# A change to a kernel

A Trainium2 kernel in raw Bass. Each change is traced through the code before it is run; then its result is given, and at the end why.

## The inputs

From the reference program:

~~~python
kernel_name = 'mk_lm_tower_d1_tok_ids1024_r4_052157'
~~~

The reference program's inputs, by name, type and shape:

~~~text
x: int32 [2, 2048]
L0_tok_tok_emb: float32 [50257, 256]
L0_tok_pos_emb: float32 [5000, 256]
L0_tok_W_in: float32 [4, 1024, 256]
L0_tok_conv_w: float32 [4, 512, 1, 4]
L0_tok_conv_b: float32 [4, 512]
L0_tok_W_B: float32 [4, 64, 512]
L0_tok_W_C: float32 [4, 512, 64]
L0_tok_D_vec: float32 [4, 512]
L0_tok_W_out: float32 [4, 256, 512]
L0_tok_ln_g: float32 [4, 256]
L0_tok_ln_b: float32 [4, 256]
L0_attn_w_kv_down: float32 [256, 128]
L0_attn_w_kv_up: float32 [128, 2048]
L0_attn_w_q: float32 [256, 1024]
L0_attn_w_out: float32 [1024, 256]
L0_ffn_Wr: float32 [256, 8]
L0_ffn_br: float32 [8]
L0_ffn_W_up: float32 [4, 256, 682]
L0_ffn_b_up: float32 [4, 682]
L0_ffn_W_down: float32 [8, 682, 256]
L0_ffn_b_down: float32 [8, 256]
~~~

## The kernel

This version passes the check below. Parts that the changes do not touch are left out, as marked.

~~~python
from contextlib import ExitStack
import concourse.bass as bass
from concourse import mybir
P = 128
F32 = mybir.dt.float32
F32R = mybir.dt.float32r
BF16 = mybir.dt.bfloat16
F16 = mybir.dt.float16
I32 = mybir.dt.int32
U32 = mybir.dt.uint32
ALU = mybir.AluOpType
ACT = mybir.ActivationFunctionType
# ... lines 13 to 15 left out
    def __init__(self, sem, per_round, before=0):
        self.sem, self.per_round, self.start = sem, per_round, per_round - before
    def at(self, rnd, count):
        return (rnd + 1) * self.per_round + count
def build_token_mixer(nc, d, h_out):
    B, T = d["x"].shape[1], d["x"].shape[2] * P
    _, L, KC, TWO_INNER = d["w_in"].shape
# ... lines 23 to 29 left out
    ROUNDS = T // BLK
# ... lines 31 to 39 left out
    with ExitStack() as ctx:
        def sb(name, shape, dt=F32):
            return ctx.enter_context(nc.sbuf_tensor(name, shape, dt))
        def sem(name):
            return ctx.enter_context(nc.semaphore(name))
        def event(name, per_round, before=0):
# ... lines 46 to 60 left out
        ids = sb("tm_ids", [P, B, ROUNDS * TB], I32)
        ids_now = sb("tm_ids_now", [P, B * TB], I32)
# ... lines 63 to 65 left out
        done = [sb(f"tm_done{b}", [P, TB, D]) for b in range(B)]
# ... lines 67 to 94 left out
        gather_begun = sem("tm_gather_begun")
# ... lines 96 to 131 left out
        def _(sp):
            for ev in stored:
                sp.sem_inc(ev.sem, ev.start)
            def load_positions(rnd):
                sp.dma_start(pos[:], d["pos_emb"][bass.ds(rnd * BLK, BLK), :]
                             .rearrange("(t p) n -> p t n", p=P)).then_inc(pos_in, 16)
            def store(rnd, u):
# ... lines 139 to 141 left out
                sp.dma_start(h_out[bass.ds(block_of * BLK + b * T, BLK), :].rearrange("(t p) n -> p t n", p=P),
                             done[b][:]).then_inc(stored[b].sem, 16)
            sp.dma_start(ids[:], d["x"]).then_inc(ids_in, 16)
# ... lines 145 to 164 left out
        def _(pool):
            for ev in (rstd_ready, y_ready, scaled, rows_ready):
                pool.sem_inc(ev.sem, ev.start)
            def gather(rnd):
                pool.tensor_copy(ids_now[:].rearrange("p (b t) -> p b t", b=B),
                                 ids[:, :, bass.ds(rnd * TB, TB)]).then_inc(ids_staged, 1)
                pool.wait_ge(ids_staged, rnd + 1)
                pool.sem_inc(gather_begun, 1)
                for i in range(B * TB):
                    pool.indirect_dma_start(
                        out=emb[:, i, :], out_offset=None, in_=d["tok_emb"],
                        in_offset=bass.IndirectOffsetOnAxis(ap=ids_now[:, i:i + 1], axis=0),
                    ).then_inc(emb_in, 16)
# ... lines 178 to 184 left out
            gather(0)
# ... lines 186 to 204 left out
            def unit(rnd, u, first, last):
# ... lines 206 to 212 left out
                if u == 1 and not last:
                    pool.wait_ge(emb_added.sem, emb_added.at(rnd, 2))
                    gather(rnd + 1)
# ... lines 216 to 436 left out
class Steps:
    def __init__(self, sem, per_unit, apart=0):
        self.sem, self.per_unit, self.apart = sem, per_unit, apart
    @property
    def start(self):
        return 2 * self.per_unit + self.apart
    def done(self, unit, count=None):
        return self.apart + (unit + 2) * self.per_unit + (self.per_unit if count is None else count)
def build_latent(nc, d, rows_in, x_t, c_t):
    TOKENS, D = rows_in.shape
# ... lines 447 to 451 left out
    with ExitStack() as ctx:
        def sb(name, shape, dt=F32):
            return ctx.enter_context(nc.sbuf_tensor(name, shape, dt))
        def sem(name):
            return ctx.enter_context(nc.semaphore(name))
# ... lines 457 to 472 left out
        stat_step = Steps(sem("la_stat_step"), 2 * TB + 1)
        aggregation_begun = sem("la_aggregation_begun")
        rstd_ready = Steps(sem("la_rstd_ready"), 1)
        z_ready = Steps(sem("la_z_ready"), TB, PAR * TB)
        turned_full = Steps(sem("la_turned_full"), KC, PAR * KC)
        x_ready = Steps(sem("la_x_ready"), KC)
        latent_full = Steps(sem("la_latent_full"), 1)
        c_ready = Steps(sem("la_c_ready"), 1)
        block = ctx.enter_context(nc.Block())
        @block.sync
        def _(sp):
            sp.dma_start(w_down[:], d["w_kv_down"].rearrange("(k p) r -> p k r", p=P)).then_inc(w_down_in, 16)
            with sp.Fori(0, GROUPS // PAR) as rnd:
                for i in range(PAR):
                    g = rnd * PAR + i
                    sp.wait_ge(z_ready.sem, z_ready.done(g - PAR))
                    sp.dma_start(rows[i][:], rows_in[bass.ds(g * GRP, GRP), :]
# ... lines 490 to 532 left out
        def _(pe):
# ... lines 534 to 537 left out
            with pe.Fori(0, GROUPS // PAR) as rnd:
                for i in range(PAR):
# ... lines 540 to 547 left out
                    if i % BANKS == BANKS - 1:
                        for j in range(i + 1 - BANKS, i + 1):
# ... lines 550 to 552 left out
                            for k in range(KC):
                                mm = pe.matmul(latent[j % BANKS][:], w_down[:, k, :],
                                               x_t[:, k, bass.ds(g * GRP, GRP)], start=(k == 0), stop=(k == KC - 1))
                            mm.then_inc(latent_full.sem, 1)
        @block.scalar
        def _(act):
            act.sem_inc(x_ready.sem, x_ready.start)
            act.sem_inc(c_ready.sem, c_ready.start)
            with act.Fori(0, GROUPS // PAR) as rnd:
                for i in range(PAR):
                    g = rnd * PAR + i
                    for k in range(KC):
                        act.wait_ge(turned_full.sem, turned_full.done(g, k + 1))
                        act.activation(x_t[:, k, bass.ds(g * GRP, GRP)], turned[i % BANKS][k][:],
                                       ACT.Copy).then_inc(x_ready.sem, 1)
                    if i % BANKS == BANKS - 1:
                        for j in range(i + 1 - BANKS, i + 1):
                            g = rnd * PAR + j
                            act.wait_ge(latent_full.sem, latent_full.done(g))
                            act.activation(c_t[:, bass.ds(g * GRP, GRP)], latent[j % BANKS][:],
                                           ACT.Copy).then_inc(c_ready.sem, 1)
def build_attention(nc, d, x_t, c_t, o_t, sums):
    TOKENS = c_t.shape[1]
    B = 2
# ... lines 577 to 597 left out
    with ExitStack() as ctx:
        def sb(name, shape, dt=F32):
            return ctx.enter_context(nc.sbuf_tensor(name, shape, dt))
        def psum(name, shape):
            return ctx.enter_context(nc.psum_tensor(name, shape, F32))
        def sem(name):
            return ctx.enter_context(nc.semaphore(name))
        def steps(name, per_unit, apart=0):
            return Steps(sem(name), per_unit, apart)
# ... lines 607 to 713 left out
        def _(sp):
            def load_qk(pair):
                one = bass.ds(pair, 1)
                sp.dma_start(w_q[:], d["w_q"][one].rearrange("a p k n -> (a p) k n")).then_inc(w_qk_in, 16)
                sp.dma_start(w_k[:], d["w_k"][one].rearrange("a p n -> (a p) n")).then_inc(w_qk_in, 16)
            def load_v(pair):
                sp.dma_start(w_v[:], d["w_v"][bass.ds(pair, 1)].rearrange("a p n -> (a p) n")).then_inc(w_v_in, 16)
            def store(g, hh, rnd):
                b, h = hh // 2, hh % 2
                for qb in range(NQB):
# ... lines 724 to 726 left out
                    sp.dma_start(o_t[bass.ds(rnd * P + h * HD, HD), cols], o_sb[i][0:HD, :]).then_inc(o_stored[i], 16)
                    sp.dma_start(sums[bass.ds(rnd * 2 + h, 1), cols], o_sb[i][HD:HD + 1, :]).then_inc(o_stored[i], 16)
# ... lines 729 to 1034 left out
def build_router(nc, d, o_t, sums, h_in, h_rows, x_rows, probs):
    FEAT, TOKENS = o_t.shape
    D = h_in.shape[1]
    KC, FC = D // P, FEAT // P
    E = d["w_r"].shape[2]
# ... lines 1040 to 1046 left out
    ROUNDS = (GROUPS - 2) // PAR
    LANDED, STORED = 48, 32
    with ExitStack() as ctx:
        def sb(name, shape, dt=F32):
            return ctx.enter_context(nc.sbuf_tensor(name, shape, dt))
        def psum(name, shape):
            return ctx.enter_context(nc.psum_tensor(name, shape, F32))
        def sem(name):
            return ctx.enter_context(nc.semaphore(name))
# ... lines 1056 to 1091 left out
        inverted = Steps(sem("ro_inverted"), 1)
        inv_hi = Steps(sem("ro_inv_hi"), 1)
        inv_lo = Steps(sem("ro_inv_lo"), 1)
        inv_spread = Steps(sem("ro_inv_spread"), FC)
        scaled = Steps(sem("ro_scaled"), FC)
        y_full = Steps(sem("ro_y_full"), TB // 2)
        h_ready = Steps(sem("ro_h_ready"), TB // 2)
        stat_step = Steps(sem("ro_stat_step"), 2 * TB + 1)
        rstd_ready = Steps(sem("ro_rstd_ready"), 1)
        z_ready = Steps(sem("ro_z_ready"), TB)
        z_turned = Steps(sem("ro_z_turned"), KC)
        z_t_ready = Steps(sem("ro_z_t_ready"), KC)
        logits_full = Steps(sem("ro_logits_full"), 1)
        soft_step = Steps(sem("ro_soft_step"), 6)
        exps_ready = Steps(sem("ro_exps_ready"), 1)
# ... lines 1107 to 1116 left out
        def _(sp):
# ... lines 1118 to 1122 left out
            with sp.Fori(0, GROUPS // PAR) as rnd:
                for i in range(PAR):
                    g = rnd * PAR + i
                    sp.wait_ge(scaled.sem, scaled.done(g - PAR))
                    sp.dma_start(sum_rows[i][:], sums[:, bass.ds(g * GRP, GRP)]).then_inc(loaded[i], 16)
                    sp.dma_start(o_slab[i][:], o_t.rearrange("(c p) t -> p c t", p=P)
                                 [:, :, bass.ds(g * GRP, GRP)]).then_inc(loaded[i], 16)
                    sp.wait_ge(h_ready.sem, h_ready.done(g - PAR))
                    sp.dma_start(rows[i][:], h_in[bass.ds(g * GRP, GRP), :]
# ... lines 1132 to 1155 left out
        def _(dve):
# ... lines 1157 to 1194 left out
            def softmax(g, i):
# ... lines 1196 to 1209 left out
                dve.tensor_tensor(probs[:, bass.ds(g * TB, TB), :], exps[i][:],
# ... lines 1211 to 1284 left out
        def _(act):
# ... lines 1286 to 1297 left out
            def turn(g, i, k, now, after, before):
# ... lines 1299 to 1308 left out
                if now:
                    act.wait_ge(h_ready.sem, h_ready.done(g))
                    act.dma_start(h_rows[bass.ds(g * GRP, GRP), :].rearrange("(t p) n -> p t n", p=P),
                                  h_new[i][:]).then_inc(stored[i], 16)
                    act.wait_ge(z_ready.sem, z_ready.done(g))
                    act.dma_start(x_rows[bass.ds(g * GRP, GRP), :].rearrange("(t p) n -> p t n", p=P),
                                  z_hat[i][:]).then_inc(stored[i], 16)
            run(act, turn)
def build_choice(nc, probs, n_chosen, slot_ids, slot_gates):
    _, TILES, E = probs.shape
    HALF = TILES // 2
    assert HALF * E == P
    SC = n_chosen // P
# ... lines 1322 to 1324 left out
    with ExitStack() as ctx:
        def sb(name, shape, dt=F32):
            return ctx.enter_context(nc.sbuf_tensor(name, shape, dt))
        def psum(name, shape):
            return ctx.enter_context(nc.psum_tensor(name, shape, F32))
        def sem(name):
            return ctx.enter_context(nc.semaphore(name))
# ... lines 1332 to 1334 left out
        dist = sb("ch_dist", [P, P], I32)
        dist_mod = sb("ch_dist_mod", [P, P], I32)
# ... lines 1337 to 1339 left out
        slot_cols = sb("ch_slot_cols", [P, TILES * E, SC])
        cand_bits = sb("ch_cand_bits", [P, STEPS, 3], I32)
# ... lines 1342 to 1345 left out
        thr = sb("ch_thr", [P, 1], I32)
        cand = sb("ch_cand", [P, 3], I32)
# ... lines 1348 to 1350 left out
        digit_bits = sb("ch_digit_bits", [P, 1], I32)
# ... lines 1352 to 1358 left out
        slot_int = sb("ch_slot_int", [P, TILES, E], I32)
        slot_col_int = sb("ch_slot_col_int", [P, TILES, E], I32)
# ... lines 1361 to 1363 left out
        in_col = sb("ch_in_col", [P, TILES * E, SC], BF16)
        info_col = sb("ch_info_col", [P, TILES, E, SC, INFO], BF16)
        hot = [sb(f"ch_hot{i}", [P, TILES, P], BF16) for i in range(2)]
        ids_f = sb("ch_ids_f", [P, E * SC])
        ps_t = [psum(f"ch_ps_t{i}", [P, P]) for i in range(2)]
        ps_c = psum("ch_ps_c", [P, 4])
        ps_i = psum("ch_ps_i", [P, E * SC, INFO])
# ... lines 1371 to 1376 left out
        hot_ready = Steps(sem("ch_hot_ready"), TILES + 1)
        placed = Steps(sem("ch_placed"), 1)
        block = ctx.enter_context(nc.Block())
        @block.gpsimd
        def _(pool):
# ... lines 1382 to 1392 left out
            pool.iota(slot_cols[:], pattern=[[0, TILES * E], [1, SC]], base=0, channel_multiplier=0,
# ... lines 1394 to 1399 left out
        def _(dve):
# ... lines 1401 to 1452 left out
            dve.sem_inc(counted, 3)
            dve.wait_ge(turned, 4)
            for i in range(2):
                then(dve.tensor_copy(slot_of[:, i * HALF:(i + 1) * HALF, :].rearrange("p t e -> p (t e)"),
                                     ps_t[i][:]))
            then(dve.tensor_copy(slot_int[:], slot_of[:]))
            then(dve.tensor_scalar(slot_col_int[:], slot_int[:], P.bit_length() - 1, None, ALU.arith_shift_right))
            then(dve.tensor_scalar(slot_int[:], slot_int[:], P - 1, None, ALU.bitwise_and))
            then(dve.tensor_copy(slot_col[:], slot_col_int[:]))
            then(dve.tensor_copy(slot_row[:], slot_int[:]))
            then(dve.tensor_tensor(in_col[:], slot_cols[:], slot_col[:].rearrange("p t e -> p (t e)").unsqueeze(2)
                                   .broadcast_to([P, TILES * E, SC]), ALU.is_equal))
            for col in range(SC):
                then(dve.tensor_tensor(info_col[:, :, :, col, :].rearrange("p t e n -> p (t e) n"),
                                       info[:].rearrange("p t e n -> p (t e) n"),
                                       in_col[:, :, col:col + 1].broadcast_to([P, TILES * E, INFO]), ALU.mult))
            dve.sem_inc(hot_ready.sem, hot_ready.start)
            with dve.Fori(0, E // 2) as rnd:
                for i in range(2):
                    e = rnd * 2 + i
                    dve.wait_ge(placed.sem, placed.done(e - 2))
                    dve.tensor_copy(slot_row_e[i][:], slot_row[:, :, bass.ds(e, 1)]
                                    .rearrange("p t e -> p (t e)")).then_inc(hot_ready.sem, 1)
                    dve.wait_ge(hot_ready.sem, hot_ready.done(e, 1))
                    for t in range(TILES):
                        dve.tensor_scalar(hot[i][:, t, :], slots[:], slot_row_e[i][:, t:t + 1], None,
                                          ALU.is_equal).then_inc(hot_ready.sem, 1)
            dve.wait_ge(placed.sem, placed.done(E - 1))
            then(dve.tensor_copy(ids_f[:], ps_i[:, :, 0]))
            then(dve.scalar_tensor_tensor(out=ids_f[:], in0=ps_i[:, :, 1], scalar=float(P), in1=ids_f[:],
                                          op0=ALU.mult, op1=ALU.add))
            then(dve.tensor_copy(slot_ids[:].rearrange("p e s -> p (e s)"), ids_f[:]))
            gates = slot_gates[:].rearrange("p e s -> p (e s)")
            then(dve.tensor_copy(gates, ps_i[:, :, 4]))
            then(dve.tensor_tensor(gates, ps_i[:, :, 3], gates, ALU.add))
            then(dve.tensor_tensor(gates, ps_i[:, :, 2], gates, ALU.add))
        @block.tensor
        def _(pe):
            pe.wait_ge(masks, 1)
            flat = probs[:].rearrange("p t e -> p (t e)")
            for i in range(2):
                pe.transpose(ps_t[i][:], flat[:, i * P:(i + 1) * P], ident[:]).then_inc(turned, 1)
            for s in range(STEPS):
                pe.wait_ge(counted, 3 * (s + 1))
                pe.matmul(ps_c[:, 0:3], same[:], counts[:], start=True, stop=True).then_inc(summed, 1)
            for s in range(2):
                pe.wait_ge(counted, 3 * (STEPS + 1 + s))
                pe.matmul(ps_c[:, 0:1], earlier[:], counts[:, 0:1], start=True, stop=True)
                pe.matmul(ps_c[:, 1:2], earlier[:], counts[:, 1:2], start=True, stop=False)
                pe.matmul(ps_c[:, 1:2], same[:], counts[:, 0:1], start=False, stop=True)
                pe.matmul(ps_c[:, 2:3], same[:], counts[:, 2:3], start=True, stop=True).then_inc(summed, 1)
            pe.wait_ge(counted, 3 * (STEPS + 3))
            for i in range(2):
                pe.transpose(ps_t[i][:], rank[:, i, :], ident[:]).then_inc(turned, 1)
            pe.sem_inc(placed.sem, placed.start)
            with pe.Fori(0, E // 2) as rnd:
                for i in range(2):
                    e = rnd * 2 + i
                    for t in range(TILES):
                        pe.wait_ge(hot_ready.sem, hot_ready.done(e, t + 2))
                        mm = pe.matmul(ps_i[:, bass.ds(e * SC, SC), :].rearrange("p s n -> p (s n)"),
                                       hot[i][:, t, :],
                                       info_col[:, t, bass.ds(e, 1)].rearrange("p a s n -> p (a s n)"),
                                       start=(t == 0), stop=(t == TILES - 1))
                    mm.then_inc(placed.sem, 1)
def build_experts(nc, d, x_rows, slot_ids, slot_gates, out):
    _, E, SC = slot_ids.shape
    TOKENS, D = x_rows.shape
    KC = D // P
    FC = d["w_up"].shape[3] // P
    SLOTS = SC * P
    with ExitStack() as ctx:
        def sb(name, shape, dt=F32):
            return ctx.enter_context(nc.sbuf_tensor(name, shape, dt))
        def psum(name, shape):
            return ctx.enter_context(nc.psum_tensor(name, shape, F32))
        def sem(name):
            return ctx.enter_context(nc.semaphore(name))
        ident = sb("ex_ident", [P, P])
        w_up = [sb(f"ex_w_up{i}", [P, KC, FC * P]) for i in range(2)]
# ... lines 1533 to 1539 stand in the diff
        w_up_lo = [sb(f"ex_w_up_lo{i}", [P, KC, FC * P], F32R) for i in range(2)]
        w_dn_hi = [sb(f"ex_w_dn_hi{i}", [P, FC, D], F32R) for i in range(2)]
        w_dn_lo = [sb(f"ex_w_dn_lo{i}", [P, FC, D], F32R) for i in range(2)]
        x_hi = [sb(f"ex_x_hi{i}", [P, KC, SLOTS], F32R) for i in range(2)]
        x_lo = [sb(f"ex_x_lo{i}", [P, KC, SLOTS], F32R) for i in range(2)]
        mid = [sb(f"ex_mid{i}", [P, SLOTS]) for i in range(2)]
        mid_hi = sb("ex_mid_hi", [P, FC, SLOTS], F32R)
        mid_lo = sb("ex_mid_lo", [P, FC, SLOTS], F32R)
        y = [sb(f"ex_y{i}", [P, SC, D]) for i in range(2)]
        ps_x = [psum(f"ex_ps_x{k}", [P, SLOTS]) for k in range(KC)]
        ps_m = [psum(f"ex_ps_m{k}", [P, SLOTS]) for k in range(2)]
        ps_y = [psum(f"ex_ps_y{k}", [P, 2, D]) for k in range(SC // 2)]
        zeroed = sem("ex_zeroed")
        set_up = sem("ex_set_up")
        weights_in = [sem(f"ex_weights_in{i}") for i in range(2)]
# ... lines 1555 to 1561 stand in the diff
        x_split = Steps(sem("ex_x_split"), KC)
        PER_K, PER_DN = 2, 2
        UP_PER, DN_PER = KC * PER_K, FC // PER_DN
        w_rounded = Steps(sem("ex_w_rounded"), UP_PER + DN_PER)
        w_split = Steps(sem("ex_w_split"), UP_PER + DN_PER)
        mid_full = Steps(sem("ex_mid_full"), FC)
        mid_ready = Steps(sem("ex_mid_ready"), 2 * FC)
        mid_split = Steps(sem("ex_mid_split"), FC)
        y_full = Steps(sem("ex_y_full"), SC // 2)
        y_step = Steps(sem("ex_y_step"), SC // 2)
        y_ready = Steps(sem("ex_y_ready"), SC)
        scattered = sem("ex_scattered")
        block = ctx.enter_context(nc.Block())
        def piece(i, n):
            if n < UP_PER:
                k, part, wide = n // PER_K, n % PER_K, FC * P // PER_K
                cs = slice(part * wide, (part + 1) * wide)
                return w_up[i][:, k, cs], w_up_hi[i][:, k, cs], w_up_lo[i][:, k, cs]
            cs = slice((n - UP_PER) * PER_DN, (n - UP_PER + 1) * PER_DN)
            return w_dn[i][:, cs, :], w_dn_hi[i][:, cs, :], w_dn_lo[i][:, cs, :]
        def run(eng, step):
            with eng.Fori(0, E // 2 - 1) as rnd:
                for i in range(2):
                    step(rnd * 2 + i, i, rnd, True)
            step(E - 2, 0, E // 2 - 1, True)
            step(E - 1, 1, E // 2 - 1, False)
        @block.sync
        def _(sp):
            with sp.Fori(0, E // 2) as rnd:
                for i in range(2):
                    e = rnd * 2 + i
                    sp.wait_ge(y_full.sem, y_full.done(e - 2))
                    sp.wait_ge(y_step.sem, y_step.done(e - 2))
                    one, grp = bass.ds(e, 1), bass.ds(rnd, 1)
                    sp.dma_start(w_up[i][:], d["w_up"][grp].rearrange("a p k n -> (a p) k n")).then_inc(weights_in[i], 16)
                    sp.dma_start(b_up[i][:], d["b_up"][grp].rearrange("a p k -> (a p) k")).then_inc(weights_in[i], 16)
                    sp.dma_start(w_dn[i][:], d["w_dn"][one].rearrange("a p k n -> (a p) k n")).then_inc(weights_in[i], 16)
                    sp.dma_start(b_dn[i][:], d["b_dn"][one].rearrange("a n -> (a n)")
# ... lines 1600 to 1638 stand in the diff
        def _(dve):
            for ev in (gates_ready, y_step, y_ready, x_split, w_split, mid_split):
                dve.sem_inc(ev.sem, ev.start)
            def split_weights(e, i, pieces):
                for n in pieces:
                    raw, hi, lo = piece(i, n)
                    dve.wait_ge(w_rounded.sem, w_rounded.done(e, n + 1))
                    dve.tensor_tensor(lo, raw, hi.bitcast(F32), ALU.subtract).then_inc(w_split.sem, 1)
            def split_rows(e, i):
                for k in range(KC):
                    dve.wait_ge(x_rounded.sem, x_rounded.done(e, k + 1))
                    dve.tensor_tensor(x_lo[i][:, k, :], ps_x[k][:], x_hi[i][:, k, :].bitcast(F32),
                                      ALU.subtract).then_inc(x_split.sem, 1)
            def step(e, i, rnd, more):
                dve.tensor_copy(gate[i][:].rearrange("p (a s) -> p a s", a=1),
                                slot_gates[:, bass.ds(e, 1), :]).then_inc(gates_ready.sem, 1)
                for c in range(FC):
                    dve.wait_ge(mid_ready.sem, mid_ready.done(e, 2 * (c + 1)))
                    dve.tensor_tensor(mid_lo[:, c, :], mid[c % 2][:], mid_hi[:, c, :].bitcast(F32),
                                      ALU.subtract).then_inc(mid_split.sem, 1)
                if more:
                    split_rows(e + 1, 1 - i)
                dve.wait_ge(gates_ready.sem, gates_ready.done(e))
                for j in range(SC // 2):
                    if more:
                        split_weights(e + 1, 1 - i, range(UP_PER) if j == 0 else range(UP_PER, UP_PER + DN_PER))
                    dve.wait_ge(y_full.sem, y_full.done(e, j + 1))
                    dve.tensor_tensor(y[i][:, 2 * j:2 * j + 2, :], ps_y[j][:],
                                      b_dn[i][:].unsqueeze(1).broadcast_to([P, 2, D]),
                                      ALU.add).then_inc(y_step.sem, 1)
                    dve.wait_ge(y_step.sem, y_step.done(e, j + 1))
                    for sc in (2 * j, 2 * j + 1):
                        dve.tensor_scalar(y[i][:, sc, :], y[i][:, sc, :], gate[i][:, sc:sc + 1], None,
                                          ALU.mult).then_inc(y_ready.sem, 1)
            split_weights(0, 0, range(UP_PER + DN_PER))
            split_rows(0, 0)
            run(dve, step)
        @block.scalar
        def _(act):
            for ev in (x_rounded, w_rounded, mid_ready):
                act.sem_inc(ev.sem, ev.start)
            def round_weights(e, i, landed):
                act.wait_ge(weights_in[i], landed)
                act.wait_ge(y_full.sem, y_full.done(e - 2))
                for n in range(UP_PER + DN_PER):
                    raw, hi, _ = piece(i, n)
                    act.activation(hi, raw, ACT.Copy).then_inc(w_rounded.sem, 1)
            def round_rows(e, i):
                for k in range(KC):
                    act.wait_ge(x_turned.sem, x_turned.done(e, k + 1))
                    act.activation(x_hi[i][:, k, :], ps_x[k][:], ACT.Copy).then_inc(x_rounded.sem, 1)
            def step(e, i, rnd, more):
                for c in range(FC):
                    act.wait_ge(mid_full.sem, mid_full.done(e, c + 1))
                    act.wait_ge(mid_split.sem, mid_split.done(e, c - 1))
                    for out in (mid[c % 2][:], mid_hi[:, c, :]):
                        act.activation(out, ps_m[c % 2][:], ACT.Silu,
                                       bias=b_up[i][:, c:c + 1]).then_inc(mid_ready.sem, 1)
                if more:
                    round_rows(e + 1, 1 - i)
                    round_weights(e + 1, 1 - i, (rnd + 1 + i) * 64)
            round_weights(0, 0, 64)
            round_rows(0, 0)
            run(act, step)
        @block.tensor
        def _(pe):
            for ev in (x_turned, mid_full, y_full):
                pe.sem_inc(ev.sem, ev.start)
            pe.wait_ge(set_up, 1)
            def product(out, hi, lo, by_hi, by_lo, first, last):
                pe.matmul(out, hi, by_hi, start=first, stop=False)
                pe.matmul(out, hi, by_lo, start=False, stop=False)
                return pe.matmul(out, lo, by_hi, start=False, stop=last)
            def turn(e, i, landed):
                pe.wait_ge(gathered[i], landed)
                pe.wait_ge(x_split.sem, x_split.done(e - 1))
                for k in range(KC):
                    for sc in range(SC):
                        mm = pe.transpose(ps_x[k][:, sc * P:(sc + 1) * P], x[i][:, sc, k * P:(k + 1) * P], ident[:])
                    mm.then_inc(x_turned.sem, 1)
            def up(e, i):
                pe.wait_ge(w_split.sem, w_split.done(e, UP_PER))
                pe.wait_ge(x_split.sem, x_split.done(e))
                for c in range(FC):
                    pe.wait_ge(mid_ready.sem, mid_ready.done(e, 2 * (c - 1)))
                    cs = slice(c * P, (c + 1) * P)
                    for k in range(KC):
                        mm = product(ps_m[c % 2][:], w_up_hi[i][:, k, cs], w_up_lo[i][:, k, cs],
                                     x_hi[i][:, k, :], x_lo[i][:, k, :], k == 0, k == KC - 1)
                    mm.then_inc(mid_full.sem, 1)
            def down(e, i):
                pe.wait_ge(w_split.sem, w_split.done(e))
                for j in range(SC // 2):
                    pe.wait_ge(y_step.sem, y_step.done(e - 1, j + 1))
                    for sc in (2 * j, 2 * j + 1):
                        cs = slice(sc * P, (sc + 1) * P)
                        for c in range(FC):
                            if sc == 0:
                                pe.wait_ge(mid_split.sem, mid_split.done(e, c + 1))
                            mm = product(ps_y[j][:, sc % 2, :], mid_hi[:, c, cs], mid_lo[:, c, cs],
                                         w_dn_hi[i][:, c, :], w_dn_lo[i][:, c, :], c == 0, c == FC - 1)
                    mm.then_inc(y_full.sem, 1)
            def step(e, i, rnd, more):
                up(e, i)
                if more:
                    turn(e + 1, 1 - i, (rnd + 1 + i) * (16 * SC))
                down(e, i)
            turn(0, 0, 16 * SC)
            run(pe, step)
def build(nc, d, out):
    TOKENS, D = out.shape
    E = d["w_dn"].shape[0]
# ... lines 1751 to 1761 left out
    with ExitStack() as ctx:
        probs = ctx.enter_context(nc.sbuf_tensor("probs", [P, TOKENS // P, E], F32))
        slot_ids = ctx.enter_context(nc.sbuf_tensor("slot_ids", [P, E, TOKENS // E // P], I32))
        slot_gates = ctx.enter_context(nc.sbuf_tensor("slot_gates", [P, E, TOKENS // E // P], F32))
        build_router(nc, d, o_t, sums, h_mixed, out, x_rows, probs)
        build_choice(nc, probs, TOKENS // E, slot_ids, slot_gates)
        build_experts(nc, d, x_rows, slot_ids, slot_gates, out)
def _layout(i):
# ... lines 1770 to 1778 left out
    B = a["x"].shape[0]
# ... lines 1780 to 1783 left out
    NG, _, FF = a["ffn_W_up"].shape
    E = a["ffn_W_down"].shape[0]
# ... lines 1786 to 1830 left out
~~~

## The check

Each version is built for the chip and then run in the instruction-level simulator with its race detector on. The run must end, and the outputs must be finite and agree with the reference within bounds. A version can fail by a data race, a semaphore race, a deadlock, NaN or inf, wrong values, a read of memory that it has not written, or a refusal by the build. The simulator fills memory that was never written with NaN and refuses most reads of bytes that still belong to an earlier tile.

## Change 1, to the kernel above

~~~diff
--- before.py
+++ after.py
@@ -1533,7 +1533,8 @@
         b_up = [sb(f"ex_b_up{i}", [P, FC]) for i in range(2)]
         w_dn = [sb(f"ex_w_dn{i}", [P, FC, D]) for i in range(2)]
         b_dn = [sb(f"ex_b_dn{i}", [P, D]) for i in range(2)]
-        ids = [sb(f"ex_ids{i}", [P, SC], I32) for i in range(2)]
+        ids_from = [sb(f"ex_ids_from{i}", [P, SC], I32) for i in range(2)]
+        ids_to = [sb(f"ex_ids_to{i}", [P, SC], I32) for i in range(2)]
         gate = [sb(f"ex_gate{i}", [P, SC]) for i in range(2)]
         x = [sb(f"ex_x{i}", [P, SC, D]) for i in range(2)]
         w_up_hi = [sb(f"ex_w_up_hi{i}", [P, KC, FC * P], F32R) for i in range(2)]
@@ -1555,7 +1556,8 @@
         gathered = [sem(f"ex_gathered{i}") for i in range(2)]
         gather_begun = sem("ex_gather_begun")
         scatter_begun = sem("ex_scatter_begun")
-        ids_ready = Steps(sem("ex_ids_ready"), 1)
+        ids_from_ready = Steps(sem("ex_ids_from_ready"), 1)
+        ids_to_ready = Steps(sem("ex_ids_to_ready"), 1)
         gates_ready = Steps(sem("ex_gates_ready"), 1)
         x_turned = Steps(sem("ex_x_turned"), KC)
         x_rounded = Steps(sem("ex_x_rounded"), KC)
@@ -1600,39 +1602,44 @@
                                  .partition_broadcast(P)).then_inc(weights_in[i], 16)
         @block.gpsimd
         def _(pool):
-            pool.sem_inc(ids_ready.sem, ids_ready.start)
+            pool.sem_inc(ids_from_ready.sem, ids_from_ready.start)
+            pool.sem_inc(ids_to_ready.sem, ids_to_ready.start)
             pool.memset(ident[:], 0.0).then_inc(zeroed, 1)
             pool.wait_ge(zeroed, 1)
             pool.affine_select(out=ident[:], in_=ident[:], compare_op=ALU.not_equal, fill=1.0, base=0,
                                pattern=[[-1, P]], channel_multiplier=1).then_inc(set_up, 1)
             def gather(e, i):
                 pool.wait_ge(x_turned.sem, x_turned.done(e - 2))
-                pool.tensor_copy(ids[i][:].rearrange("p (a s) -> p a s", a=1),
-                                 slot_ids[:, bass.ds(e, 1), :]).then_inc(ids_ready.sem, 1)
-                pool.wait_ge(ids_ready.sem, ids_ready.done(e))
+                pool.sem_inc(gather_begun, 1)
+                pool.tensor_copy(ids_from[i][:].rearrange("p (a s) -> p a s", a=1),
+                                 slot_ids[:, bass.ds(e, 1), :]).then_inc(ids_from_ready.sem, 1)
+                pool.wait_ge(ids_from_ready.sem, ids_from_ready.done(e))
                 pool.sem_inc(gather_begun, 1)
                 for sc in range(SC):
                     pool.indirect_dma_start(
                         out=x[i][:, sc, :], out_offset=None, in_=x_rows,
-                        in_offset=bass.IndirectOffsetOnAxis(ap=ids[i][:, sc:sc + 1], axis=0),
+                        in_offset=bass.IndirectOffsetOnAxis(ap=ids_from[i][:, sc:sc + 1], axis=0),
                     ).then_inc(gathered[i], 16)
             def scatter(e, i):
+                pool.tensor_copy(ids_to[i][:].rearrange("p (a s) -> p a s", a=1),
+                                 slot_ids[:, bass.ds(e, 1), :]).then_inc(ids_to_ready.sem, 1)
+                pool.wait_ge(ids_to_ready.sem, ids_to_ready.done(e))
                 pool.wait_ge(y_ready.sem, y_ready.done(e))
                 pool.sem_inc(scatter_begun, 1)
                 for sc in range(SC):
                     pool.indirect_dma_start(
-                        out=out, out_offset=bass.IndirectOffsetOnAxis(ap=ids[i][:, sc:sc + 1], axis=0),
+                        out=out, out_offset=bass.IndirectOffsetOnAxis(ap=ids_to[i][:, sc:sc + 1], axis=0),
                         in_=y[i][:, sc, :], in_offset=None, compute_op=ALU.add,
                     ).then_inc(scattered, 16)
                 pool.wait_ge(scattered, (e + 1) * (16 * SC))
                 pool.sem_inc(scatter_begun, 1)
             gather(0, 0)
+            gather(1, 1)
             with pool.Fori(0, E // 2 - 1) as rnd:
                 for i in range(2):
                     e = rnd * 2 + i
-                    gather(e + 1, 1 - i)
+                    gather(e + 2, i)
                     scatter(e, i)
-            gather(E - 1, 1)
             scatter(E - 2, 0)
             scatter(E - 1, 1)
         @block.vector
~~~

### Trace

1. Hunks in order.
 - Buffers: `ids` (two of [P, SC], I32) becomes `ids_from` and `ids_to`, two each.
 - Semaphores: `ids_ready` becomes `ids_from_ready` and `ids_to_ready`, both `Steps(..., 1)`.
 - Pool start: two `sem_inc` lines instead of one.
 - `gather`: gains a `sem_inc(gather_begun, 1)` after the first wait, and uses `ids_from`.
 - `scatter`: makes its own copy of `slot_ids` into `ids_to[i]` and waits for it.
 - Order: `gather(1, 1)` moves in front of the loop, the loop does `gather(e + 2, i)` then `scatter(e, i)`, and the tail `gather(E - 1, 1)` is gone.

2. Sizes. `HALF * E == P` gives TILES*E = 256. `slot_ids` has TOKENS // E // P columns per expert, so TILES = E*SC and E*E*SC = 256. SC must be at least 2 for `ps_y`, and SC = 4 fills `[P, SLOTS]` to 512 fp32, one bank of 2 KiB. So E = 8 and SC = 4 fit. The loop runs three rounds, e = 0..5, and gathers 2..7. Every expert is gathered once and scattered once, in 0..7 order. The two added buffers hold 2*4*4 = 32 bytes per partition, so no sum is needed. One more semaphore is held.

3. Do the new counters agree? `start` is 2 and `done(e)` is e + 3. After the copy of expert 0 the value is 3, and `done(0)` is 3. At e = 5 it is 8 against 8, and at e = 7 it is 10 against 10. Gathers and scatters each run in ascending order, so both counters hold. After Pool's start increment, the only incrementer of each is Pool's own copy, which closes the count.

4. Is `ids_from[i]` overwritten while an earlier gather still reads it? `gather(2, 0)` first runs `pool.wait_ge(x_turned.sem, x_turned.done(e - 2))`, that is the turn of expert 0. The turn itself waits `gathered[0]` >= 64, the full count of the four DMAs. By the Trainium skill's DMA page the full increment means the data landed, so those DMAs are over. The same wait protects `x[0]`, read only by the transposes; PE matmuls complete in order and each k's last one increments. The first two gathers need KC and 2*KC, which PE's start increment of 2*KC gives.

5. Is `gathered[i]` mixed up? `gather(2, 0)` increments it only after turn 0 has passed its wait of 64. Turn 2 waits (0 + 1 + 1)*64 = 128. Turn 7, from step 6 (rnd 3, i 0), waits 4*64 = 256 on `gathered[1]`, filled by gathers 1, 3, 5, 7. These are ordered.

6. `ids_to[i]`: the copy in scatter e overwrites what scatter e - 2 read. Scatter e - 2 ended with `pool.wait_ge(scattered, (e + 1) * (16 * SC))` in its own e, a full count. Closed. The accumulating DMAs on `out` stay serial between experts by that same wait. The copy is an SBUF tensor copy from I32 to I32 on Pool, legal, and `slot_ids` was filled in an earlier block.

7. Deadlock? `gather(3, 1)` stands after `scatter(0, 0)` and needs turn 1, which PE does in step 0 after `up(0)`, with gather 1 already issued. `scatter(0, 0)` needs `y_ready` of 0, which needs `down(0)`, after turn 1. At e = 1, PE step 1 wants gather 2, already issued before scatter 0. In step 2 turn 3 wants gather 3, after scatter 0 and before scatter 1; scatter 0 depends only on step 0. No cycle. At the end gather 7 precedes scatter 5, and turn 7 in step 6 is satisfied.

8. What keeps DVE off `y[i]` while scatter reads it? DVE writes `y[i]` after `dve.wait_ge(y_full.sem, y_full.done(e, j + 1))`. No engine but Pool waits on `scattered`, so protection was transitive through gathers. Previously gather e came after the wait that ends scatter e - 2, so turn e, `down(e)` and the y write all followed it. Now gather e precedes scatter e - 2 on Pool.

9. Is another path left? In PE `step`, `turn(e + 1, ...)` comes before `down(e, i)` when `more` holds. Take e = 2: turn 3 waits gather 3, which Pool issues after `scatter(0, 0)` has waited 64 on `scattered`. So `down(2)` and DVE's write of `y[0]` follow scatter 0. Middle trip e = 4: turn 5 needs gather 5, issued after scatter 2. Also held. e = 6: turn 7 needs gather 7, issued after scatter 4. Held.

10. Last trip, e = 7: `step(E - 1, 1, E // 2 - 1, False)` has no turn. Pool's order there is gather 7, scatter 5, scatter 6, scatter 7. `down(7)` waits `w_split.done(7)`, `y_step.done(6, ...)` and `mid_split` of 7. These trace to weights (SP waits `y_full` and `y_step` of 5), to turn 7, and to DVE step 6. Turn 7 needs gather 7, which precedes scatter 5. Step 6's y writes follow turn 7 and imply scatter 4 only. DVE's step 7 waits on `gates_ready`, `mid_ready`, rounding and `y_full`, none fed by Pool after gather 7. Nothing orders scatter 5's DMA reads of `y[1]` before DVE's `tensor_tensor(y[i][:, 2 * j:2 * j + 2, :], ...)` of expert 7.

11. Could DMA timing save it? Scatter 5 may start once `y_ready` of 5 is met and two steps of compute lie between, so values may come out right, but no semaphore imposes that. The added `sem_inc(gather_begun, 1)` has no waiter and orders nothing.

12. Weighing: counters, indices, `x`, `ids_from`, `ids_to` and liveness hold. The one fault is the write of `y[1]` for expert E - 1 against the scatter reads of expert E - 3, ordered before by gather E - 1 following scatter E - 3 and no longer so. The forecast is a data race in SBUF, reported by the race detector.

Verdict before the run: it fails with a data race (chance of passing: 8 in 100).

### Result

The version failed with a data race.

~~~text
RaceCondition: Single-core race (core 0)
WRITE(ex_y1) without proper synchronization with prior op READ(ex_y1) that updates ex_scattered to 336, but this WRITE only waited on ex_scattered >= 320. The prior op is SDMA packets on SWDGE queue 0 (qPoolDynamic) engines 0,1,2,3,4,5,6,7,8,9,10,11,12,13,14,15 (#84 on engine 0).
Prior Instruction I-22685 :  PL DMACopy out=[dt.float32@out_0_set:[[256, 4096], [1, 256]]] in=[dt.float32@ex_y1_set:[[1024, 128], [1, 256]], dt.int32@ex_ids_to1_set:[[4, 128], [1, 1]], R[Pool_last_index_22683]] queue=qPoolDynamic mode=Copy oob_is_err=True cce_op=AluOpType.add single_packet=False ant_dge_precooked=False  update:S[ex_scattered]+=16
Current Instruction I-23011 : DVE TensorTensor wait:S[ex_y_full]>=19 out=[dt.float32@ex_y1_set:[[1024, 128], [1, 512]]] in=[dt.float32@ex_ps_y0_set:[[512, 128], [1, 512]], dt.float32@ex_b_dn1_set:[[256, 128], [0, 2], [1, 256]]] op=AluOpType.add  update:S[ex_y_step]++1
~~~

## Trying a fix

Step 10 found this fault. The DVE wait `ex_y_full>=19` is `y_full.done(7, 1)`; the known `ex_scattered >= 320` covers scatter 4, and the increment to 336 belongs to scatter 5. The last DVE step must wait for scatter 5's full 384.

~~~diff
--- before.py
+++ after.py
@@ -1667,4 +1667,6 @@
                     split_rows(e + 1, 1 - i)
                 dve.wait_ge(gates_ready.sem, gates_ready.done(e))
+                if not more:
+                    dve.wait_ge(scattered, (e - 1) * (16 * SC))
                 for j in range(SC // 2):
                     if more:
~~~

At e = 7 the wait asks for 6 * 64 = 384, all of scatters 0 to 5, before either write of `y[1]`. Scatter 5 needs only `y_ready` of expert 5, so no cycle arises. Scatter 6's increments come after Pool's own wait for 384, so they are ordered after the counted ones. Earlier experts remain covered by gather e + 1 and its turn. The remaining risk is a second fault that the first one hid. Chance of passing: 91 in 100.

The patched version passed the check.

The pass confirms that this wait closes the race; the patched version was not run on a chip. It cures the fault with no more order than expert 7 needs, and keeps the split ids and the lookahead. It gives up only the overlap of scatter 5 with expert 7's writes. A wait on PE before `down(7)` would also serve. "Scatter 5 needs only `y_ready`" is false: Pool must also pass gather 7's `x_turned` wait and scatter 4. None of these needs a write of `y[1]` for expert 7, so the conclusion that no cycle arises holds.

## Why change 1 failed

A compute engine's write over bytes that a DMA reads must be ordered after that DMA's full completion; the race report names such a write, DVE's of `ex_y1`, that lacks this order. Before the change, `gather(E - 1, 1)` stood after scatter E - 3, so the last turn, `down` and the DVE write followed it. By the Trainium skill's overview, engines are independent and unsynchronised access is a real hazard, so a chip is exposed too; whether timing corrupts a run was not tried.

The trace in hindsight. Steps 8, 9 and 10 decide the case and hold in their conclusions. One detail of step 10 is false: with `more` False, DVE's step 7 waits on no rounding event, since `split_rows` and `split_weights` for expert 7 run in step 6, and the list leaves out `y_step`. Neither is fed by Pool after gather 7. Step 11's doubt, whether values would still come out right, stays open, since the race report does not settle it. SC = 4, which step 2 took as a fit, is confirmed by the `[4, 128]` pattern of `ex_ids_to1`. The patched version adds the one order that step 10 found missing, and its pass shows no second fault behind it.

To carry over. When a prefetch is moved ahead of a drain on one queue, list the buffers that other engines protected only through that old order, and trace the last trip separately, where the lookahead that covers the earlier trips is absent.
